# A change to a kernel

A Trainium2 kernel in raw Bass. Each change is traced through the code before it is run; then its result is given, and at the end why.

## The inputs

From the reference program:

~~~python
kernel_name = 'mk_gnn_ffn_d2_gnn_r32_da4e1a'
~~~

The reference program's inputs, by name, type and shape:

~~~text
x: float32 [96, 1024]
src: int32 [1632]
dst: int32 [1632]
edge_type_5: int32 [1632]
L0_gnn_edge_type_weights: float32 [4]
L0_gnn_wq: float32 [1024, 1024]
L0_gnn_bq: float32 [1024]
L0_gnn_wk: float32 [1024, 1024]
L0_gnn_bk: float32 [1024]
L0_gnn_wv: float32 [1024, 1024]
L0_gnn_bv: float32 [1024]
L0_gnn_wiq: float32 [1024, 1024]
L0_gnn_biq: float32 [1024]
L0_gnn_wik: float32 [1024, 1024]
L0_gnn_bik: float32 [1024]
L0_gnn_wiv: float32 [1024, 1024]
L0_gnn_biv: float32 [1024]
L0_gnn_wo: float32 [1024, 1024]
L0_gnn_bo: float32 [1024]
L0_ffn_W_exp: float32 [1024, 4096]
L0_ffn_b_exp: float32 [4096]
L0_ffn_up_weights: float32 [12, 2048, 2, 2]
L0_ffn_up_bias: float32 [4096]
L0_ffn_down_weights: float32 [12, 2048, 2, 2]
L0_ffn_W_con: float32 [4096, 1024]
L0_ffn_b_con: float32 [1024]
L0_ffn_down_bias: float32 [1024]
L1_gnn_rms_w: float32 [1024]
L1_gnn_W_down: float32 [1024, 256]
L1_gnn_Wl: float32 [256, 256]
L1_gnn_Wr: float32 [256, 256]
L1_gnn_att: float32 [4, 64]
L1_gnn_W_up: float32 [256, 1024]
L1_ffn_weight: float32 [1024, 1024]
L1_ffn_disha: float32 [64, 1024]
~~~

## The kernel

This version passes the check below. Parts that the changes do not touch are left out, as marked.

~~~python
from contextlib import ExitStack
import concourse.bass as bass
from concourse import mybir
F32 = mybir.dt.float32
F32R = mybir.dt.float32r
I32 = mybir.dt.int32
BF16 = mybir.dt.bfloat16
ALU = mybir.AluOpType
ACT = mybir.ActivationFunctionType
AX = mybir.AxisListType
P = 128
BANK = 512
T = 96
D = 1024
KD = D // P
HID = 4096
HEADS, HD = 16, 64
E = 1632
ET = (E + P - 1) // P
# ... lines 20 to 24 left out
SLOTS = 3
SLAB = 4096
STAGES = 6
GRP = 64
NT = HID // P
BIG = 1.0e30
LN_EPS, RMS_EPS = 1e-5, 1e-6
GNN = ["q", "k", "iq", "ik", "v", "iv", "o"]
# ... lines 33 to 39 stand in the diff
NSPLIT = 3
STREAM = GNN_SLABS + EXP_SLABS + CON_SLABS
def slot_of(slab):
    return slab % SLOTS if slab < STREAM else (2, 0)[slab - STREAM]
def split_parts(slab):
    if slab < GNN_SLABS:
        return (0, 0, 2, 1, 0, 0, 1, 1, 3, 3, 2, 1, 3, 3)[slab]
    return 3 if slab == STREAM else PARTS
def split_no(slab, part):
    return sum(split_parts(i) for i in range(slab)) + min(part, split_parts(slab) if slab < STREAM + 2 else 0)
# ... lines 50 to 55 left out
def program(nc, A, out):
    with ExitStack() as ctx:
        def sb(name, shape, dt=F32):
            return ctx.enter_context(nc.sbuf_tensor(name, shape, dt))
        def sem(name):
            return ctx.enter_context(nc.semaphore(name))
        ring = sb("ring", [P, SLOTS, SLAB])
# ... lines 63 to 65 left out
        bcs = sb("bcs", [T, D])
# ... lines 67 to 71 left out
        dst_hot = sb("dst_hot", [P, ET, T], F32R)
        loop_hot = sb("loop_hot", [T, T], F32R)
        src_live = sb("src_live", [P, ET, T])
# ... lines 75 to 77 left out
        code = sb("code", [P, ET])
        later = sb("later", [P, ET])
        live = sb("live", [P, ET])
        stands = sb("stands", [P, ET])
        live_code = sb("live_code", [P, ET])
# ... lines 83 to 106 left out
        e_lo = sb("e_lo", [P, LT, H1])
        pooled = sb("pooled", [P, T])
# ... lines 109 to 154 stand in the diff
            ("lr_lo", [T, 2 * G1], F32R),
            ("alpha", [T, 2 * H1, T], F32),
# ... lines 157 to 163 stand in the diff
        fmv, fm_hiv, fm_lov = ([f[:, i, :].rearrange("p (k t) -> p k t", t=T) for i in range(n)]
                               for f, n in ((fm, 3), (fm_hi, 2), (fm_lo, 2)))
        sfm = [small_fm[:, i, :].rearrange("p (k t) -> p k t", t=T) for i in range(3)]
# ... lines 167 to 173 stand in the diff
        down_in, up_in = sem("down_in"), sem("up_in")
# ... lines 175 to 186 stand in the diff
        xT_turned, xT_ready = sem("xT_turned"), sem("xT_ready")
# ... lines 188 to 194 stand in the diff
        shifted, exped = sem("shifted"), sem("exped")
        probs_ready = sem("probs_ready")
# ... lines 197 to 200 left out
        up1_done, up1_read = sem("up1_done"), sem("up1_read")
        up2_turned, up2_fm = sem("up2_turned"), sem("up2_fm")
        up2_done, up2_read0, up2_read1 = sem("up2_done"), sem("up2_read0"), sem("up2_read1")
        act_turned, act_biased, act_fm = sem("act_turned"), sem("act_biased"), sem("act_fm")
        dn1_done, dn1_read0, dn1_read1 = sem("dn1_done"), sem("dn1_read0"), sem("dn1_read1")
# ... lines 206 to 219 left out
        up_done = sem("up_done")
        fin_done, fin_ready = sem("fin_done"), sem("fin_ready")
# ... lines 222 to 231 stand in the diff
            return (ET - 1, 1, P, src_live[:, ET - 1:ET, :]), (ET, 1, T, ident[0:T, None, 0:T])
        def spread_low(engine, c, t0, n, w, hot):
            k = (t0 - 4 * c) * H1
            return engine.tensor_tensor(
# ... lines 236 to 241 stand in the diff
        @block.sync
# ... lines 243 to 280 stand in the diff
            sp.dma_start(ring[:, 0, 2048:3072].rearrange("p (k n) -> p k n", k=2)[:, :, G1:], A["w_r"]).then_inc(down_in, 16)
            sp.wait_ge(lo_ready, split_no(STREAM - SLOTS + 1, PARTS - 1) + 1)
            sp.dma_start(ring[:, 1, 0:2048], A["w_up"]).then_inc(up_in, 16)
            sp.dma_start(ring[0:64, 1, 2048:3072], A["disha"]).then_inc(up_in, 16)
            sp.dma_start(ring[64:128, 1, 2048:3072], A["disha"]).then_inc(up_in, 16)
            sp.wait_ge(lo_ready, split_no(STREAM - 1, PARTS - 1) + 1)
            sp.dma_start(ring[:, 2, :], A["stream"][STREAM]).then_inc(slab_in[2], 16)
            sp.wait_ge(lr_done, 1)
            sp.dma_start(ring[:, 0, :], A["stream"][STREAM + 1]).then_inc(slab_in[0], 16)
            for n in range(2):
                sp.wait_ge(fin_ready, n + 1)
                sp.dma_start(out[:, n * BANK:(n + 1) * BANK], xc[:, n * BANK:(n + 1) * BANK]).then_inc(out_done, 16)
# ... lines 293 to 310 stand in the diff
            nc.gpsimd.affine_select(out=ident[:], in_=ident[:], compare_op=ALU.not_equal, fill=1.0, base=0,
                                    pattern=[[-1, P]], channel_multiplier=1).then_inc(consts, 1)
            def root(n):
                pool.wait_ge(var_ready, n)
                nc.gpsimd.tensor_tensor(rstd[:], mv[:, 1:2], minus_half[:], ALU.pow).then_inc(rstd_ready, 1)
            root(1)
# ... lines 317 to 320 left out
            nc.gpsimd.memset(after[:], 1.0).then_inc(pool_step, 1)
            pool.wait_ge(pool_step, 3)
            nc.gpsimd.affine_select(out=after[:], in_=after[:], compare_op=ALU.is_gt, fill=0.0, base=0,
# ... lines 324 to 394 stand in the diff
            pool.wait_ge(rms_ready, 1)
            nc.gpsimd.tensor_tensor(rms[:], rms[:], rstd[:], ALU.mult).then_inc(rms_ready, 1)
            for c in range(3):
# ... lines 398 to 400 left out
                spread_low(nc.gpsimd, c, *groups(c)[0]).then_inc(rhs_lo_ready, 1)
            root(4)
        @block.scalar
        def _(act):
            act.dma_start(edge_cols[:], A["edge_cols"]).then_inc(edge_in, 16)
            act.dma_start(by_feature[:], A["by_feature"]).then_inc(small_in, 16)
            act.dma_start(etw[:], A["etw"].broadcast_to([T, 4])).then_inc(small_in, 16)
# ... lines 408 to 430 left out
            for j in range(6):
                for n in range(2):
# ... lines 433 to 441 left out
                    to, result = tok[:, j % 2, n * BANK:(n + 1) * BANK], bank[2 * (j % 2) + n][0:T, :]
                    if j in (0, 1, 4):
                        act.wait_ge(rstd_ready, 1)
                        nc.scalar.mul(to, result, rstd[:]).then_inc(tok_ready[j], 1)
                    else:
                        nc.scalar.copy(to, result).then_inc(tok_ready[j], 1)
# ... lines 448 to 454 left out
            def evac_up1(m):
                act.wait_ge(up1_done, m + 1)
                for h in range(2):
                    take_step(by_group, m, 6, h, nc.scalar.copy).then_inc(up1_read, 1)
            for n in range(EXP_SLABS):
# ... lines 460 to 463 left out
                act.wait_ge(part_used, PARTS * (GNN_SLABS + n + 1))
# ... lines 465 to 467 left out
                    act.wait_ge(rstd_ready, 2)
                nc.scalar.mul(tok[:, n % 2, 0:BANK], bank[n % 4][0:T, :], rstd[:]).then_inc(exp_tok, 1)
# ... lines 470 to 476 stand in the diff
            def gelu(c):
                act.wait_ge(act_biased, c + 1)
                g = B1[:, 4 * c:4 * c + 4, :]
                nc.scalar.activation(g, g, ACT.Gelu).then_inc(act_fm, 1)
            def evac_dn1(m):
                act.wait_ge(dn1_done, m + 1)
                take_step(by_group, m, STEP[m], 0, nc.scalar.copy).then_inc(dn1_read0, 1)
            for c in range(8):
                gelu(c)
                if c >= 6:
# ... lines 487 to 492 stand in the diff
                    split_until(GNN_SLABS + EXP_SLABS + c - 2, 3)
                act.wait_ge(dn2_done, c + 1)
                nc.scalar.copy(z_hi[:, 4 * c:4 * c + 4, :],
                               bank[(6, 2)[c % 2]][:, 0:4 * T].rearrange("p (r t) -> p r t", t=T)).then_inc(dn2_read0, 1)
                if c >= 1:
                    split_until(GNN_SLABS + EXP_SLABS + c - 1, 3 if c == 1 else 2)
# ... lines 499 to 501 left out
            nc.scalar.mul(lr_hi[:], bank[7][0:T, :], rms[:]).then_inc(lr_split, 1)
            act.wait_ge(lr_split, 2)
            nc.scalar.mul(tok[:, 1, 0:BANK], bank[7][0:T, :], rms[:]).then_inc(lr_ready, 1)
            for i in range(8):
# ... lines 506 to 510 left out
                nc.scalar.mul(small_fm[:, i % 2, 0:w], bank[i % 4][:, 0:w], 0.2).then_inc(z_scaled, 1)
            act.wait_ge(pair_shift, 1)
            nc.scalar.activation(alpha[:, 0:H1, :], alpha[:, 0:H1, :], ACT.Exp).then_inc(pair_exp, 1)
            split_until(STREAM + 2, 0)
        @block.tensor
        def _(pe):
            def part(i, c, lhs, dst, first, last):
# ... lines 518 to 525 left out
                for k in range(2):
# ... lines 527 to 531 left out
                    if split:
                        nc.tensor.matmul(b, lhs[1][:, tile, :], hi[:, cols], start=start, stop=False)
                        nc.tensor.matmul(b, lhs[1][:, tile, :], lo[:, cols], start=False, stop=False)
                        mm = nc.tensor.matmul(b, lhs[2][:, tile, :], hi[:, cols], start=False, stop=stop)
                    else:
                        mm = nc.tensor.matmul(b, lhs[0][:, tile, :], raw[:, cols], start=start, stop=stop)
# ... lines 538 to 541 left out
            def turn8(src, done, half_ready=None, before=0):
                for c in range(2):
                    if half_ready is not None:
                        pe.wait_ge(half_ready, before + c + 1)
                    for k in range(4):
                        mm = nc.tensor.transpose(bank[4 + c][:, k * T:(k + 1) * T],
# ... lines 548 to 552 left out
            def half(j, n, lhs, parts=range(PARTS)):
# ... lines 554 to 560 left out
            def probs_turn(g):
                pe.wait_ge(probs_ready, g + 1)
                for c in (2 * g, 2 * g + 1):
                    for i in range(4):
                        mm = nc.tensor.transpose(bank[4 + c][0:T, i * T:(i + 1) * T], S3[:, 4 * c + i, :],
# ... lines 566 to 570 left out
            for j in range(6):
# ... lines 572 to 588 left out
                half(j, 1, inputs[j], range(0, 2))
# ... lines 590 to 592 left out
                half(j, 1, inputs[j], range(2, 3))
                if j == 5:
# ... lines 595 to 602 stand in the diff
                    for t in range(ET):
                        mm = nc.tensor.matmul(bank[7][0:T, 0:T], dst_hot[:, t, :].bitcast(F32), src_hot[:, t, :],
                                              start=(t == 0), stop=(t == ET - 1))
                    mm.then_inc(counts_done, 1)
                if j == 4:
                    pe.wait_ge(fm_ready[3], 2)
                    pe.wait_ge(counts_read, 1)
                    for c in range(2):
                        if c == 1:
                            turn(4)
                        for par in range(2):
                            for i in range(4):
                                k = 4 * c + i
                                mm = nc.tensor.matmul(bank[SCORE[c][par]][0:T, i * T:(i + 1) * T],
                                                      fmv[2][64 * par:64 * par + 64, k, :],
                                                      fmv[0][64 * par:64 * par + 64, k, :], start=True, stop=True)
                            mm.then_inc(scores_done, 1)
            for c in range(2):
                pe.wait_ge(tok_ready[5], c + 1)
                pe.wait_ge(probsT_ready, 4)
                for k in range(4 * c, 4 * c + 4):
                    for par in range(2):
                        h = 2 * k + par
                        mm = nc.tensor.matmul(bank[2 + c][64 * par:64 * par + 64, (k - 4 * c) * T:(k - 4 * c + 1) * T],
                                              tok[:, 1, h * HD:(h + 1) * HD], PT[:, par * 8 + k, :],
                                              start=True, stop=True)
                mm.then_inc(attended, 1)
# ... lines 630 to 643 left out
            def exp_turn(n):
                pe.wait_ge(exp_tok, n + 1)
                if n >= 2:
                    pe.wait_ge(exp_fm, n - 1)
                for k in range(4):
# ... lines 649 to 658 stand in the diff
                if m == 0:
# ... lines 660 to 666 stand in the diff
                    exp_turn(n - 1)
                if n >= 3 and n % 2:
# ... lines 669 to 671 left out
            def turn4(c, src, b, done):
                for i in range(4 * c, 4 * c + 4):
                    mm = nc.tensor.transpose(b[:, (i - 4 * c) * T:(i - 4 * c + 1) * T], src[0:T, i * P:(i + 1) * P],
                                             ident[0:T, 0:T])
                mm.then_inc(done, 1)
            pe.wait_ge(up1_read, 8)
            pe.wait_ge(composed, 2)
            def up2(m):
                pe.wait_ge(up2_fm, max(2 * m + 2, 6 * (m % 2)))
# ... lines 681 to 687 stand in the diff
                if c >= 6:
                    pe.wait_ge(up2_fm, c - 5)
                turn4(c, U, bank[UPT[c]], up2_turned)
# ... lines 691 to 696 left out
            def dn1(m):
                pe.wait_ge(act_fm, 2 * m + 2)
                if STEP[m] == 2:
                    pe.wait_ge(act_biased, 6)
# ... lines 701 to 709 stand in the diff
                    pe.wait_ge(act_biased, c - 5)
                turn4(c, V, bank[UPT[c]], act_turned)
# ... lines 712 to 714 left out
                dn1(m)
            pe.wait_ge(dn1_read0, 4)
# ... lines 717 to 729 stand in the diff
                slab = GNN_SLABS + EXP_SLABS + s
                for parts in (range(0, 1), range(1, 2), range(2, 4)):
                    for k in range(2):
                        for c in parts:
                            n = split_no(slab, c)
                            pe.wait_ge(lo_ready, n + 1)
# ... lines 736 to 739 left out
                            mm = nc.tensor.matmul(b, z_lo[:, 4 * s + c, :], hi, start=False, stop=(c == 3))
                            if k == 1:
                                mm.then_inc(part_used, 1)
                            elif c == 3:
                                mm.then_inc(con_half, 1)
# ... lines 745 to 770 left out
            for m in range(2):
                for k in range(KD):
                    mm = nc.tensor.matmul(bank[6][:, m * T:(m + 1) * T], small[:, k * G1 + m * P:k * G1 + (m + 1) * P],
# ... lines 774 to 776 left out
            for k in range(2):
                mm = nc.tensor.matmul(bank[7][0:T, :], sfm[2][:, k, :], small[:, 2048 + k * 512:2048 + (k + 1) * 512],
# ... lines 779 to 782 left out
            def messages(c):
                w = min(BANK, EL - c * BANK)
                for f in range(2):
# ... lines 786 to 788 left out
                    for half, rows in enumerate((lr_hi, lr_lo)):
                        if half == 1 and i == 0:
                            pe.wait_ge(lr_split, 2)
                        for side, hot in enumerate((src_by_node, dst_by_node)):
                            mm = nc.tensor.matmul(bank[i % 4][:, 0:w], rows[:, side * G1 + f * P:side * G1 + (f + 1) * P],
# ... lines 794 to 796 left out
            def logits(c):
# ... lines 798 to 802 left out
                for t in range(4 * c, min(4 * c + 4, LT)):
                    w = P if t < ET else T
                    for f in range(2):
                        mm = nc.tensor.matmul(bank[(5, 7)[c % 2]][0:w, t * H1:(t + 1) * H1],
# ... lines 807 to 809 left out
            def spread(c):
# ... lines 811 to 813 left out
                for t in range(4 * c, min(4 * c + 4, LT)):
                    w, dst = (P, dst_hot[:, t, :]) if t < ET else (T, loop_hot[:])
# ... lines 816 to 869 left out
        def _(dve):
            steps = [0]
            def step(ins):
                steps[0] += 1
                ins.then_inc(dve_step, 1)
                dve.wait_ge(dve_step, steps[0])
# ... lines 876 to 899 left out
            def take_xT(t0, split, scale=None):
                for c in range(2):
                    dve.wait_ge(xT_turned, t0 + c + 1)
                    src = bank[4 + c][:, 0:4 * T].rearrange("p (k t) -> p k t", t=T)
# ... lines 904 to 911 left out
            def take_turn(j, dst, split=None):
                for c in range(2):
                    dve.wait_ge(turned[j], c + 1)
                    src = bank[4 + c][:, 0:4 * T].rearrange("p (k t) -> p k t", t=T)
                    ks = slice(4 * c, 4 * c + 4)
                    b = bias_fm[:, BIAS[j], ks, None].broadcast_to([P, 4, T])
                    ins = nc.vector.tensor_tensor(dst[:, ks, :], src, b, ALU.add)
# ... lines 919 to 942 left out
            nc.vector.tensor_tensor(dst_hot[:], dst_col[:, :, None].broadcast_to([P, ET, T]), nodes,
                                    ALU.is_equal).then_inc(hot_made, 1)
# ... lines 945 to 956 left out
            nc.vector.tensor_tensor(src_hot[:], src_col[:, :, None].broadcast_to([P, ET, T]), nodes,
                                    ALU.is_equal).then_inc(hot_made, 1)
            step(nc.vector.tensor_scalar(live[:], later[:], 0.0, None, ALU.is_equal))
            step(nc.vector.tensor_scalar(code[:], type_col, 0.0, 4.0, ALU.is_equal, ALU.mult))
# ... lines 961 to 968 stand in the diff
                                                op0=ALU.max, op1=ALU.add))
            step(nc.vector.tensor_copy(mtmp[:, 0, :], bank[6][0:T, 0:T]))
            step(nc.vector.tensor_scalar(mtmp[:, 1, :], mtmp[:, 0, :], 0.0, 4.0, ALU.is_equal, ALU.mult))
            step(nc.vector.tensor_tensor(mtmp[:, 1, :], mtmp[:, 1, :], ident[0:T, 0:T], ALU.mult))
            step(nc.vector.tensor_tensor(mtmp[:, 0, :], mtmp[:, 0, :], mtmp[:, 1, :], ALU.add))
# ... lines 974 to 979 left out
            nc.vector.tensor_scalar(absent[:], count[:], 0.0, -BIG, ALU.is_equal, ALU.mult).then_inc(counts_read, 1)
            sub_until(9, 1)
            dve.wait_ge(part_used, PARTS * 6)
            take_turn(3, fmv[0])
            sub_until(10, 2)
            def take_scores(c):
                for par in range(2):
                    dve.wait_ge(scores_done, 2 * c + par + 1)
                    at = (par * 8 + c * 4) * T
                    nc.vector.scalar_tensor_tensor(out=S[:, at:at + 4 * T].rearrange("p (h t) -> p h t", t=T),
# ... lines 990 to 992 left out
                                                   op0=ALU.mult, op1=ALU.add).then_inc(scores_read, 1)
# ... lines 994 to 1005 left out
            for g in range(2):
# ... lines 1007 to 1010 left out
                nc.vector.tensor_tensor(sl, sl, den[:, 8 * g:8 * g + 8, None].broadcast_to([T, 8, T]),
                                        ALU.mult).then_inc(probs_ready, 1)
# ... lines 1013 to 1026 left out
            dve.wait_ge(biased, 1)
            for n in range(2):
                cols = slice(n * BANK, (n + 1) * BANK)
                dve.wait_ge(part_used, PARTS * (13 + n))
                step(nc.vector.tensor_tensor(x[:, cols], x[:, cols], bank[n][0:T, :], ALU.add))
                st = nc.vector.bn_stats(stats[:, n, :], x[:, cols])
                if n == 0:
                    sub_until(14, 2)
            step(st)
# ... lines 1036 to 1068 stand in the diff
            evac_up2(3)
            def evac_dn1(m):
                dve.wait_ge(dn1_done, m + 1)
                take_step(by_group, m, STEP[m], 1, nc.vector.tensor_copy).then_inc(dn1_read1, 1)
            for c in range(8):
                dve.wait_ge(act_turned, c + 1)
                nc.vector.tensor_tensor(B1[:, 4 * c:4 * c + 4, :],
                                        bank[UPT[c]][:, 0:4 * T].rearrange("p (k t) -> p k t", t=T),
                                        upb[:, 4 * c:4 * c + 4, None].broadcast_to([P, 4, T]), ALU.add).then_inc(act_biased, 1)
# ... lines 1078 to 1082 left out
            def split_dn2(c):
                dve.wait_ge(dn2_read0, c + 1)
                nc.vector.tensor_tensor(z_lo[:, 4 * c:4 * c + 4, :],
                                        bank[(6, 2)[c % 2]][:, 0:4 * T].rearrange("p (r t) -> p r t", t=T),
                                        z_hi[:, 4 * c:4 * c + 4, :].bitcast(F32), ALU.subtract).then_inc(dn2_read1, 1)
            sub_until(CON, 2)
            for c in range(8):
                dve.wait_ge(dn2_turned, c + 1)
                if c == 0:
                    dve.wait_ge(dn1_done, 4)
# ... lines 1093 to 1102 left out
            split_dn2(7)
            sub_until(CON + 7, 0)
            sub_until(STREAM, 0)
# ... lines 1106 to 1111 stand in the diff
                step(nc.vector.tensor_tensor(x[:, cols], x[:, cols], bank[n][0:T, :], ALU.add))
                st = nc.vector.bn_stats(stats[:, n, :], x[:, cols])
            step(st)
            center()
            dve.wait_ge(centered, 6)
# ... lines 1117 to 1121 left out
            nc.vector.tensor_scalar(ms[:], ms[:], RMS_EPS, None, ALU.add).then_inc(ms_ready, 1)
# ... lines 1123 to 1143 left out
            def weigh(c):
                dve.wait_ge(e_done, c + 1)
                for t0, n, w, hot in groups(c):
                    logits = bank[(5, 7)[c % 2]][0:w, t0 * H1:(t0 + n) * H1]
                    high, low = (e[0:w, t0:t0 + n, :].rearrange("p t h -> p (t h)") for e in (e_hi, e_lo))
# ... lines 1149 to 1197 left out
            nc.vector.tensor_reduce(pooled[:], xT[:, :, :].rearrange("p k t -> p t k"), AX.X, ALU.add).then_inc(xT_ready, 1)
            sub_until(STREAM + 2, 0)
            for n in range(2):
# ... lines 1201 to 1204 left out
                nc.vector.scalar_tensor_tensor(out=xc[:, cols], in0=bank[2 + n][0:T, :], scalar=rstd[:],
                                               in1=x[:, cols], op0=ALU.mult, op1=ALU.add).then_inc(fin_ready, 1)
def lay_out(i):
# ... lines 1208 to 1217 left out
    con = a["L0_ffn_W_con"].reshape(GRP, NT, 2, D).transpose(2, 0, 1, 3).reshape(P, NT, D)
    slabs += [con[:, 4 * s:4 * s + 4].reshape(P, SLAB) for s in range(CON_SLABS)]
    slabs += halves(a["L1_ffn_weight"].T)
    def coefs(w):
# ... lines 1222 to 1231 stand in the diff
        return np.concatenate([v, np.full(EP - E, -1, v.dtype)])
    att = np.zeros((P, 2, H1), np.float32)
    for h in range(H1):
        att[64 * (h % 2):64 * (h % 2) + 64, h // 2, h] = a["L1_gnn_att"].reshape(H1, 64)[h]
# ... lines 1236 to 1254 left out
def kernel(**inputs):
# ... lines 1256 to 1259 left out
    A = {k: nc.dram_tensor(f"in_{k}", v.shape, mybir.dt.from_np(v.dtype), kind="ExternalInput").ap()
# ... lines 1261 to 1265 left out
~~~

## The check

Each version is built for the chip and then run in the instruction-level simulator with its race detector on. The run must end, and the outputs must be finite and agree with the reference within bounds. A version can fail by a data race, a semaphore race, a deadlock, NaN or inf, wrong values, a read of memory that it has not written, or a refusal by the build. The simulator fills memory that was never written with NaN and refuses most reads of bytes that still belong to an earlier tile. The race detector takes semaphore waits and drains, with what follows from them, as order. Queue order serves between TensorE's matmuls and transposes, except in the row-tile case below; on another engine it does not order a compute instruction's write after an earlier compute instruction's read, whatever the distance. It also counts as data races, when nothing orders them, two engines on one PSUM bank and 32-partition quadrant, reads included; two matmuls from different row tiles of one tiling mode into one bank and quadrant; and two Pool instructions in which different Q7 cores both read or both write the same 16 partitions, the cores being counted from each operand's start partition. A wait on an engine's compute instruction covers its earlier compute instructions. Most reads of SBUF or PSUM bytes last written under another tensor's name are refused, padding included.

## Change 1, to the kernel above

~~~diff
--- before.py
+++ after.py
@@ -33,7 +33,7 @@
 GNN_SLABS = 2 * len(GNN)
 EXP_SLABS = 8
 CON_SLABS = 8
-STAGED = 24
+EARLY = NT * (2 ** STAGES - 2)
 FEATS = 7 * KD + 2 * NT + 2 * H1
 PARTS = 4
 PART = SLAB // PARTS
@@ -109,46 +109,46 @@
         def phase(*tensors):
             with ExitStack() as space:
                 return [space.enter_context(nc.sbuf_tensor(name, shape, dt)) for name, shape, dt in tensors]
-        MIX = (("low{}", [P, NT, P], F32), ("high{}", [P, NT, P], F32))
-        def mixes(n):
-            return [(name.format(n), shape, dt) for name, shape, dt in MIX]
-        mix_low, mix_high, stage, ends, after, fm, fm_hi, fm_lo = phase(
-            *mixes(1),
-            ("stage", [P, HID], F32),
+        MIX = (("up_low{}", [P, NT, GRP]), ("early0{}", [P, EARLY]), ("early1{}", [P, EARLY]),
+               ("up_high{}", [P, NT, GRP]), ("dn_low{}", [P, NT, GRP]), ("dn_high{}", [P, NT, GRP]))
+        def mixes(n, skip=0):
+            return [(name.format(n), shape, F32) for name, shape in MIX[skip:]]
+        up_low, early0, early1, up_high, dn_low, dn_high, ends, after, fm, fm_hi, fm_lo, bias2 = phase(
+            *mixes(""),
             ("ends", [P, 2, EP], F32),
             ("after", [P, EP], BF16),
             ("fm", [P, 3, KD * T], F32),
             ("fm_hi", [P, 2, KD * T], F32R),
-            ("fm_lo", [P, 2, KD * T], F32R))
+            ("fm_lo", [P, 2, KD * T], F32R),
+            ("bias2", [T, D], F32))
+        mix = (up_low, up_high, dn_low, dn_high)
+        early = (early0, early1)
         keys, dst_bc = ends[:, 0, :], ends[:, 1, :]
         junk = dst_bc.bitcast(BF16)[:, 0:EP]
-        _, _, _, src_hot, dst_code, S3 = phase(
+        *_, src_hot, dst_code, S3 = phase(
             *mixes("_1b"),
-            ("stage_1b", [P, HID], F32),
             ("src_hot", [P, ET, T], F32),
             ("dst_code", [P, ET, T], F32),
             ("scores", [T, HEADS, T], F32))
-        _, _, _, PT = phase(
+        *_, PT = phase(
             *mixes("_1c"),
-            ("stage_1c", [P, HID], F32),
             ("probs_by_source", [T, HEADS, T], F32))
-        _, _, V, B0, B1, U, cur_even, cur_odd = phase(
+        *_, B0, B1, U = phase(
             *mixes("_2"),
-            ("V", [P, HID], F32),
             ("B0", [P, NT, T], F32),
             ("B1", [P, NT, T], F32),
-            ("U", [P, HID], F32),
-            ("cur_even", [P, NT * 32], F32),
-            ("cur_odd", [P, NT * 16], F32))
-        by_node, _, z_lo, z_hi = phase(
-            ("by_node", [P, 2, NT * GRP], F32),
-            ("high_2b", [P, NT, P], F32),
+            ("U", [P, HID], F32))
+        V, by_node = phase(
+            ("V", [P, HID], F32),
+            ("by_node", [P, 2, NT * GRP], F32))
+        z_lo, *_, z_hi = phase(
             ("z_lo", [P, HID], F32R),
+            ("between_2b", [P, 2 * EARLY + 4 * NT * GRP - HID], F32),
             ("z_hi", [P, NT, T], F32R))
         z_lo = z_lo[:, 0:NT * T].rearrange("p (n t) -> p n t", t=T)
-        _, hot_by_node, edge_rhs, edge_rhs_lo, lr_hi, lr_lo, alpha, small_fm, msg = phase(
+        hot_by_node, _, edge_rhs, edge_rhs_lo, lr_hi, lr_lo, alpha, small_fm, msg = phase(
+            ("hot_by_node", [P, 2, NT * GRP], F32R),
             ("by_node_3", [P, 2, NT * GRP], F32),
-            ("hot_by_node", [P, 2, NT * GRP], F32R),
             ("edge_rhs", [P, LT, H1, T], F32R),
             ("edge_rhs_lo", [P, 2, 4 * H1, T], F32R),
             ("lr_hi", [T, 2 * G1], F32R),
@@ -157,7 +157,6 @@
             ("small_fm", [P, 3, KD * T], F32),
             ("msg", [P, 2, EL], F32))
         bank = [ctx.enter_context(nc.psum_tensor(f"bank{i}", [P, BANK], F32)) for i in range(8)]
-        rows = mix_high[0:T, :, :].rearrange("p a n -> p (a n)")[:, 0:3 * D].rearrange("p (a n) -> p a n", a=3)
         by_group = U[:, :].rearrange("p (c g x) -> p g x c", g=NT, x=2)
         by_place = V[:, :].rearrange("p (g r x) -> p r x g", r=NT, x=2)
         S = S3[:, :, :].rearrange("p h t -> p (h t)")
@@ -167,7 +166,6 @@
         src_by_node = hot_by_node[0:T, 0, 0:EL]
         dst_by_node = hot_by_node[0:T, 1, 0:EL]
         x_in = sem("x_in")
-        rows_in = sem("rows_in")
         edge_in, ends_in = sem("edge_in"), sem("ends_in")
         small_in = sem("small_in")
         slab_in = [sem(f"slab_in{i}") for i in range(SLOTS)]
@@ -175,12 +173,13 @@
         hi_ready, lo_ready = sem("hi_ready"), sem("lo_ready")
         part_used = sem("part_used")
         coef_in = [sem(f"coef_in{i}") for i in range(4)]
+        bo_in, bias_in, con_biased = sem("bo_in"), sem("bias_in"), sem("con_biased")
+        dn_high_grown = sem("dn_high_grown")
         consts = sem("consts")
         loops_ready = sem("loops_ready")
-        hot_made, pool_hot = sem("hot_made"), sem("pool_hot")
-        composed, zeroed = sem("composed"), sem("zeroed")
-        running, upper_composed = sem("running"), sem("upper_composed")
-        biased, bcs_ready = sem("biased"), sem("bcs_ready")
+        hot_made = sem("hot_made")
+        composed = sem("composed")
+        biased = sem("biased")
         centered = sem("centered")
         var_ready, rstd_ready = sem("var_ready"), sem("rstd_ready")
         ms_ready, rms_ready = sem("ms_ready"), sem("rms_ready")
@@ -188,7 +187,6 @@
         tok_ready = [sem(f"tok_ready_{n}") for n in GNN]
         turned = [sem(f"turned_{n}") for n in GNN]
         fm_ready = [sem(f"fm_ready_{n}") for n in GNN]
-        live_ready = sem("live_ready")
         counts_done, counts_read = sem("counts_done"), sem("counts_read")
         soft_ready = sem("soft_ready")
         scores_done, scores_read = sem("scores_done"), sem("scores_read")
@@ -222,10 +220,9 @@
         out_done = sem("out_done")
         dve_step, act_step, pool_step = sem("dve_step"), sem("act_step"), sem("pool_step")
         block = ctx.enter_context(nc.Block())
-        def take_step(to, m, pair, j, copy):
-            first = 8 * m + 4 * j
-            return copy(to[0:T, first:first + 4, :, :],
-                        bank[pair + j][0:T, :].rearrange("p (n x c) -> p n x c", n=4, x=2))
+        def take_step(to, m, pair, x, copy):
+            return copy(to[0:T, 8 * m:8 * m + 8, x, :],
+                        bank[pair + x][0:T, :].rearrange("p (n c) -> p n c", n=8))
         def groups(c):
             if c < 3:
                 return ((4 * c, 4, P, src_live[:, 4 * c:4 * c + 4, :]),)
@@ -236,6 +233,14 @@
                 edge_rhs_lo[0:w, c % 2, k:k + n * H1, :].rearrange("p (n h) t -> p n h t", h=H1),
                 hot[:, :, None, :].broadcast_to([w, n, H1, T]),
                 e_lo[0:w, t0:t0 + n, :, None].broadcast_to([w, n, H1, T]), ALU.mult)
+        def grow(engine, k, s, groups=slice(0, NT)):
+            n = 2 ** s
+            before, at = NT * (n - 2), NT * (2 * n - 2)
+            cur = early[k % 2][:, before:before + NT * n].rearrange("p (g n) -> p g n", g=NT)
+            to = (early[k % 2][:, at:at + NT * 2 * n].rearrange("p (g n) -> p g n", g=NT)
+                  if s < STAGES - 1 else mix[k])[:, groups, :].rearrange("p g (b n) -> p g b n", b=2)
+            many = groups.stop - groups.start
+            return engine.tensor_tensor(to, cur[:, groups, None, :].broadcast_to([P, many, 2, n]), to, ALU.mult)
         SCORE = ((6, 7), (0, 1))
         STEP = (6, 2, 6, 2)
         UPT = (4, 5, 0, 1, 2, 3, 4, 5)
@@ -243,38 +248,33 @@
         def _(sp):
             def load(i):
                 sp.dma_start(ring[:, i % SLOTS, :], A["stream"][i]).then_inc(slab_in[i % SLOTS], 16)
-            def load_round(r):
-                for s in range(SLOTS):
-                    yield s
-                    sp.dma_start(ring[:, s, :],
-                                 A["stream"][bass.ds(r * SLOTS + s, 1)].rearrange("o p n -> (o p) n")
-                                 ).then_inc(slab_in[s], 16)
+            def coef(k):
+                sp.dma_start(early[k % 2][:], A["coef"][k, :, 0:EARLY]).then_inc(coef_in[k], 16)
+                sp.dma_start(mix[k][:, :, :].rearrange("p g n -> p (g n)"), A["coef"][k, :, EARLY:]).then_inc(coef_in[k], 16)
             sp.dma_start(x[:], A["x"]).then_inc(x_in, 16)
             for i in range(SLOTS):
                 load(i)
-            rounds = GNN_SLABS // SLOTS
-            with sp.Fori(1, rounds + 1) as r:
-                for s in load_round(r):
-                    sp.wait_ge(part_used, (r * SLOTS + s - SLOTS + 1) * PARTS)
-            for i in range((rounds + 1) * SLOTS, GNN_SLABS + SLOTS):
-                sp.wait_ge(part_used, (i - SLOTS + 1) * PARTS)
+            sp.dma_start(bcs[:], A["rows"][0:1, :].broadcast_to([T, D])).then_inc(bo_in, 16)
+            for i in range(SLOTS, STREAM):
+                if i - SLOTS < GNN_SLABS:
+                    sp.wait_ge(part_used, (i - SLOTS + 1) * PARTS)
+                else:
+                    sp.wait_ge(lo_ready, split_no(i - SLOTS, PARTS - 1) + 1)
                 load(i)
-            def split_round(r):
-                for s in load_round(r):
-                    sp.wait_ge(lo_ready, (r * SLOTS + s - SLOTS - GNN_SLABS + 1) * PARTS + split_no(GNN_SLABS, 0))
-            start = GNN_SLABS + SLOTS
-            for i in range(start, -(-start // SLOTS) * SLOTS):
-                sp.wait_ge(lo_ready, split_no(i - SLOTS, PARTS - 1) + 1)
-                load(i)
-            with sp.Fori(-(-start // SLOTS), STAGED // SLOTS) as r:
-                split_round(r)
-            sp.wait_ge(composed, 4)
-            load(STAGED)
-            for i in range(STAGED + 1, STAGED + SLOTS):
-                sp.wait_ge(lo_ready, split_no(i - SLOTS, PARTS - 1) + 1)
-                load(i)
-            with sp.Fori(STAGED // SLOTS + 1, STREAM // SLOTS) as r:
-                split_round(r)
+                if i == 5:
+                    coef(0)
+                if i == 8:
+                    coef(1)
+                if i == 10:
+                    sp.wait_ge(biased, 1)
+                    sp.dma_start(bcs[:], A["rows"][1:2, :].broadcast_to([T, D])).then_inc(bias_in, 16)
+                    sp.dma_start(bias2[:], A["rows"][2:3, :].broadcast_to([T, D])).then_inc(bias_in, 16)
+                if i == 20:
+                    sp.wait_ge(composed, 1)
+                    coef(2)
+                if i == 24:
+                    sp.wait_ge(composed, 2)
+                    coef(3)
             sp.wait_ge(lo_ready, split_no(STREAM - SLOTS, PARTS - 1) + 1)
             sp.dma_start(ring[:, 0, 0:2048], A["w_down"]).then_inc(down_in, 16)
             sp.dma_start(ring[:, 0, 2048:3072].rearrange("p (k n) -> p k n", k=2)[:, :, 0:G1], A["w_l"]).then_inc(down_in, 16)
@@ -293,18 +293,6 @@
             sp.wait_ge(out_done, 32)
         @block.gpsimd
         def _(pool):
-            stages = [stage] * 3 + [ring[:, STAGED % SLOTS, :]]
-            def coefs(k):
-                src = A["coef"][k]
-                stage = stages[k]
-                for s in range(STAGES):
-                    rows = 2 ** (STAGES + 1 - s)
-                    width = NT * 2 ** (s + 1)
-                    at = NT * (2 ** (s + 1) - 2)
-                    row_src = src[s].rearrange("(r f) -> r f", r=rows)
-                    pool.dma_start(stage[:, at:at + width],
-                                   row_src[:, None, :].broadcast_to([rows, 2 ** s, width])
-                                   ).then_inc(coef_in[k], 16)
             nc.gpsimd.memset(ident[:], 0.0).then_inc(pool_step, 1)
             nc.gpsimd.memset(minus_half[:], -0.5).then_inc(pool_step, 1)
             pool.wait_ge(pool_step, 2)
@@ -324,71 +312,21 @@
                                     pattern=[[1, EP]], channel_multiplier=-1).then_inc(consts, 1)
             pool.wait_ge(slab_in[2], 16)
             pool.dma_start(ends[:, :, :].bitcast(I32), A["ends"][None, :, :].broadcast_to([P, 2, EP])).then_inc(ends_in, 16)
-            pool.wait_ge(slab_in[7 % SLOTS], 16 * (7 // SLOTS + 1))
-            pool.dma_start(rows, A["rows"][None, :, :].broadcast_to([T, 3, D])).then_inc(rows_in, 16)
-            nc.gpsimd.memset(mix_low[:, :, :].rearrange("p n c -> p (n c)"), 0.0).then_inc(zeroed, 1)
-            pool.wait_ge(hot_made, 2)
-            pool.wait_ge(live_ready, 1)
-            nc.gpsimd.tensor_tensor(src_live[:], src_hot[:], stands[:, :, None].broadcast_to([P, ET, T]),
-                                    ALU.mult).then_inc(pool_hot, 1)
-            nc.gpsimd.tensor_tensor(dst_code[:], dst_hot[:].bitcast(F32), live_code[:, :, None].broadcast_to([P, ET, T]),
-                                    ALU.mult).then_inc(pool_hot, 1)
-            pool.wait_ge(rows_in, 16)
+            pool.wait_ge(bo_in, 16)
             pool.wait_ge(centered, 2)
-            nc.gpsimd.tensor_tensor(x[:], x[:], rows[:, 0, :], ALU.add).then_inc(biased, 1)
-            nc.gpsimd.tensor_tensor(bcs[:], rows[:, 1, :], rows[:, 2, :], ALU.add).then_inc(bcs_ready, 1)
-            pool.wait_ge(biased, 1)
-            pool.wait_ge(bcs_ready, 1)
-            nc.gpsimd.memset(mix_high[:, :, :].rearrange("p n c -> p (n c)"), 0.0).then_inc(zeroed, 1)
-            pool.wait_ge(slab_in[9 % SLOTS], 16 * (9 // SLOTS + 1))
-            coefs(0)
-            done = 3
-            for k in range(4):
-                mix = (mix_low, mix_high)[k % 2]
-                pool.wait_ge(coef_in[k], 16 * STAGES)
-                cur = stages[k][:, 0:NT * 2].rearrange("p (g n) -> p g n", g=NT)
-                for s in range(1, STAGES):
-                    n = 2 ** s
-                    at = NT * (2 * n - 2)
-                    coef = stages[k][:, at:at + NT * 2 * n].rearrange("p (g b n) -> p g b n", g=NT, b=2)
-                    if s < STAGES - 1:
-                        dst = (cur_even, cur_odd)[s % 2][:, 0:NT * 2 * n]
-                        new = dst.rearrange("p (g b n) -> p g b n", g=NT, b=2)
-                        ins = nc.gpsimd.tensor_tensor(new, cur[:, :, None, :].broadcast_to([P, NT, 2, n]), coef, ALU.mult)
-                        if k == 2 and s == STAGES - 2:
-                            ins.then_inc(running, 1)
-                            pool.wait_ge(running, 1)
-                        else:
-                            ins.then_inc(pool_step, 1)
-                            done += 1
-                            pool.wait_ge(pool_step, done)
-                        cur = dst.rearrange("p (g n) -> p g n", g=NT)
-                        continue
-                    if k < 2:
-                        pool.wait_ge(zeroed, k + 1)
-                    if k == 2:
-                        pool.wait_ge(lo_ready, split_no(STAGED - SLOTS, PARTS - 1) + 1)
-                        coefs(3)
-                        pool.wait_ge(up1_done, 4)
-                    if k == 3:
-                        pool.wait_ge(up2_done, 4)
-                    for h in range(1 if k == 2 else 2):
-                        hs = slice(64 * h, 64 * h + 64)
-                        new = mix[hs, :, 64 * h:64 * h + 64].rearrange("p g (b n) -> p g b n", b=2)
-                        ins = nc.gpsimd.tensor_tensor(new, cur[hs, :, None, :].broadcast_to([64, NT, 2, n]),
-                                                      coef[hs], ALU.mult)
-                        if h == 0 and k != 2:
-                            ins.then_inc(pool_step, 1)
-                            done += 1
-                            pool.wait_ge(pool_step, done)
-                    ins.then_inc(composed, 1)
-                    pool.wait_ge(composed, k + 1)
-                if k < 2:
-                    coefs(k + 1)
-                if k == 0:
-                    root(2)
-                if k == 2:
-                    pool.wait_ge(upper_composed, 1)
+            nc.gpsimd.tensor_tensor(x[:], x[:], bcs[:], ALU.add).then_inc(biased, 1)
+            root(2)
+            pool.wait_ge(coef_in[3], 32)
+            pool.wait_ge(lo_ready, split_no(GNN_SLABS + EXP_SLABS, 0))
+            for s in range(1, STAGES):
+                grow(nc.gpsimd, 3, s).then_inc(dn_high_grown, 1)
+                if s < STAGES - 1:
+                    pool.wait_ge(dn_high_grown, s)
+            pool.wait_ge(bias_in, 32)
+            pool.wait_ge(centered, 4)
+            nc.gpsimd.tensor_tensor(x[:], x[:], bcs[:], ALU.add).then_inc(pool_step, 1)
+            pool.wait_ge(pool_step, 4)
+            nc.gpsimd.tensor_tensor(x[:], x[:], bias2[:], ALU.add).then_inc(con_biased, 1)
             root(3)
             pool.wait_ge(ms_ready, 1)
             nc.gpsimd.tensor_tensor(rms[:], ms[:], minus_half[:], ALU.pow).then_inc(rms_ready, 1)
@@ -470,7 +408,7 @@
             evac_up1(2)
             evac_up1(3)
             act.wait_ge(composed, 3)
-            act.wait_ge(upper_composed, 1)
+            act.wait_ge(dn_high_grown, 1)
             for m in range(4):
                 act.wait_ge(up2_done, m + 1)
                 take_step(by_place, m, STEP[m], 0, nc.scalar.copy).then_inc(up2_read0, 1)
@@ -487,6 +425,7 @@
                     evac_dn1(c - 6)
             evac_dn1(2)
             evac_dn1(3)
+            act.wait_ge(dn_high_grown, STAGES - 1)
             act.dma_start(by_node[0:T, :, 0:EP].bitcast(I32), A["ends"][None, :, :].broadcast_to([T, 2, EP])).then_inc(idx_in, 16)
             for c in range(8):
                 if c >= 2:
@@ -595,8 +534,7 @@
                     probs_turn(1)
                 half(j, 1, inputs[j], range(3, PARTS))
                 if j == 3:
-                    pe.wait_ge(hot_made, 2)
-                    pe.wait_ge(pool_hot, 2)
+                    pe.wait_ge(hot_made, 3)
                     for t in range(ET):
                         nc.tensor.matmul(bank[6][0:T, 0:T], src_hot[:, t, :], dst_code[:, t, :],
                                          start=(t == 0), stop=(t == ET - 1))
@@ -649,10 +587,12 @@
                     mm = nc.tensor.transpose(bank[4 + n % 2][:, k * T:(k + 1) * T],
                                              tok[:, n % 2, k * P:(k + 1) * P], ident[0:T, 0:T])
                 mm.then_inc(exp_turned, 1)
-            def first_step(m, fm_in, mix, pair):
+            def first_step(m, fm_in, by, pair):
                 for g in range(8):
-                    mm = nc.tensor.matmul(bank[pair + g // 4][0:T, (g % 4) * P:(g % 4 + 1) * P],
-                                          fm_in[:, 8 * m + g, :], mix[:, 8 * m + g, :], start=True, stop=True)
+                    for x in range(2):
+                        half = slice(64 * x, 64 * x + 64)
+                        mm = nc.tensor.matmul(bank[pair + x][0:T, g * GRP:(g + 1) * GRP],
+                                              fm_in[half, 8 * m + g, :], by[half, 8 * m + g, :], start=True, stop=True)
                 return mm
             def up1(m):
                 pe.wait_ge(exp_fm, 2 * m + 2)
@@ -660,7 +600,7 @@
                     pe.wait_ge(composed, 1)
                 else:
                     pe.wait_ge(up1_read, 2 * m)
-                first_step(m, B1, mix_low, 6).then_inc(up1_done, 1)
+                first_step(m, B1, up_low, 6).then_inc(up1_done, 1)
             for n in range(EXP_SLABS):
                 expand(n)
                 if n >= 1:
@@ -681,7 +621,7 @@
                 if m >= 2:
                     pe.wait_ge(up2_read0, m - 1)
                     pe.wait_ge(up2_read1, m - 1)
-                first_step(m, B0, mix_high, STEP[m]).then_inc(up2_done, 1)
+                first_step(m, B0, up_high, STEP[m]).then_inc(up2_done, 1)
             for c in range(8):
                 if c < 2:
                     pe.wait_ge(exp_fm, 8)
@@ -701,9 +641,8 @@
                 if m >= 2:
                     pe.wait_ge(dn1_read0, m - 1)
                     pe.wait_ge(dn1_read1, m - 1)
-                first_step(m, B1, mix_low, STEP[m]).then_inc(dn1_done, 1)
+                first_step(m, B1, dn_low, STEP[m]).then_inc(dn1_done, 1)
             pe.wait_ge(composed, 3)
-            pe.wait_ge(upper_composed, 1)
             pe.wait_ge(up2_fm, 8)
             for c in range(8):
                 if c >= 6:
@@ -717,13 +656,15 @@
             pe.wait_ge(dn1_read1, 4)
             def dn2(c):
                 if c == 0:
-                    pe.wait_ge(composed, 4)
+                    pe.wait_ge(dn_high_grown, STAGES - 1)
                 pe.wait_ge(dn2_fm, c + 1)
                 if c >= 2:
                     pe.wait_ge(dn2_read1, c - 1)
                 for i in range(4):
-                    mm = nc.tensor.matmul(bank[(6, 2)[c % 2]][:, i * T:(i + 1) * T],
-                                          mix_high[:, 4 * c + i, :], B1[:, 4 * c + i, :], start=True, stop=True)
+                    for x in range(2):
+                        half = slice(64 * x, 64 * x + 64)
+                        mm = nc.tensor.matmul(bank[(6, 2)[c % 2]][half, i * T:(i + 1) * T],
+                                              dn_high[half, 4 * c + i, :], B1[half, 4 * c + i, :], start=True, stop=True)
                 mm.then_inc(dn2_done, 1)
             def contract_last(s):
                 pe.wait_ge(dn2_read1, s + 1)
@@ -961,8 +902,12 @@
             step(nc.vector.tensor_tensor(code[:], code[:], type_col, ALU.add))
             step(nc.vector.tensor_tensor(stands[:], src_col, dst_col, ALU.not_equal))
             step(nc.vector.tensor_tensor(stands[:], stands[:], live[:], ALU.mult))
-            nc.vector.tensor_tensor(live_code[:], live[:], code[:], ALU.mult).then_inc(live_ready, 1)
+            step(nc.vector.tensor_tensor(live_code[:], live[:], code[:], ALU.mult))
+            dve.wait_ge(hot_made, 2)
+            nc.vector.tensor_tensor(dst_code[:], dst_hot[:].bitcast(F32), live_code[:, :, None].broadcast_to([P, ET, T]),
+                                    ALU.mult).then_inc(hot_made, 1)
             sub_until(9, 0)
+            nc.vector.tensor_tensor(src_live[:], src_hot[:], stands[:, :, None].broadcast_to([P, ET, T]), ALU.mult)
             dve.wait_ge(counts_done, 1)
             dve.wait_ge(soft_ready, 1)
             step(nc.vector.scalar_tensor_tensor(out=sp_t[:, 3, :], in0=etw[:], scalar=0.0, in1=sp_t[:, 2, :],
@@ -1036,33 +981,42 @@
             center()
             take_xT(2, True)
             sub_until(15, 0)
-            dve.wait_ge(bcs_ready, 1)
-            step(nc.vector.tensor_tensor(x[:], x[:], bcs[:], ALU.add))
+            def compose(k, s, *groups):
+                if s == 1:
+                    dve.wait_ge(coef_in[k], 32)
+                ins = grow(nc.vector, k, s, *groups)
+                if s < STAGES - 1:
+                    step(ins)
+                elif groups[0].stop == NT:
+                    ins.then_inc(composed, 1)
             for n in range(EXP_SLABS):
                 sub_until(GNN_SLABS + min(n + 2, EXP_SLABS), 2)
                 dve.wait_ge(exp_turned, n + 1)
                 nc.vector.tensor_tensor(B1[:, 4 * n:4 * n + 4, :],
                                         bank[4 + n % 2][:, 0:4 * T].rearrange("p (k t) -> p k t", t=T),
                                         bexp[:, 4 * n:4 * n + 4, None].broadcast_to([P, 4, T]), ALU.add).then_inc(exp_fm, 1)
+                k = n // 4
+                if n % 4 == 0:
+                    for s in (1, 2, 3):
+                        compose(k, s)
+                elif n % 4 == 1:
+                    compose(k, 4)
+                    compose(k, 5, slice(0, NT // 4))
+                elif n % 4 == 2:
+                    compose(k, 5, slice(NT // 4, NT))
+                elif n == 7:
+                    for s in (1, 2, 3, 4):
+                        compose(2, s)
+            compose(2, 5, slice(0, NT))
+            dve.wait_ge(composed, 3)
+            dve.wait_ge(dn_high_grown, 1)
             def evac_up2(m):
                 dve.wait_ge(up2_done, m + 1)
                 take_step(by_place, m, STEP[m], 1, nc.vector.tensor_copy).then_inc(up2_read1, 1)
-            dve.wait_ge(running, 1)
-            dve.wait_ge(up1_done, 4)
-            n = GRP // 2
-            at = NT * (2 * n - 2)
-            nc.vector.tensor_tensor(
-                mix_low[64:128, :, 64:128].rearrange("p g (b n) -> p g b n", b=2),
-                cur_even[64:128, :].rearrange("p (g n) -> p g n", g=NT)[:, :, None, :].broadcast_to([64, NT, 2, n]),
-                stage[64:128, at:at + NT * 2 * n].rearrange("p (g b n) -> p g b n", g=NT, b=2), ALU.mult
-            ).then_inc(upper_composed, 1)
             for c in range(8):
                 dve.wait_ge(up2_turned, c + 1)
                 nc.vector.tensor_copy(B0[:, 4 * c:4 * c + 4, :],
                                       bank[UPT[c]][:, 0:4 * T].rearrange("p (k t) -> p k t", t=T)).then_inc(up2_fm, 1)
-                if c == 6:
-                    dve.wait_ge(composed, 3)
-                    dve.wait_ge(upper_composed, 1)
                 if c >= 6:
                     evac_up2(c - 6)
             evac_up2(2)
@@ -1106,6 +1060,7 @@
             for n in range(2):
                 cols = slice(n * BANK, (n + 1) * BANK)
                 if n == 0:
+                    dve.wait_ge(con_biased, 1)
                     dve.wait_ge(con_half, 1)
                 else:
                     dve.wait_ge(part_used, PARTS * STREAM)
@@ -1222,10 +1177,11 @@
         low, high = [], []
         for s in range(STAGES):
             v = w[s].reshape(NT, 2, 2 ** (5 - s), 2 ** s, 2, 2)
-            low.append(v.transpose(1, 2, 5, 0, 4, 3).reshape(-1))
+            low.append(v.transpose(1, 2, 5, 0, 4, 3))
             v = w[s + 6].reshape(2 ** (5 - s), 2 ** s, NT, 2, 2, 2)
-            high.append(v.transpose(3, 0, 5, 2, 4, 1).reshape(-1))
-        return [np.stack(low), np.stack(high)]
+            high.append(v.transpose(3, 0, 5, 2, 4, 1))
+        return [np.concatenate([np.repeat(v.reshape(2 ** (STAGES + 1 - s), -1), 2 ** s, axis=0)
+                                for s, v in enumerate(half)], axis=1) for half in (low, high)]
     def by_feature(v, k):
         return v.reshape(k, P).T
     def edge_list(v):
~~~

### Trace

1. Hunks in order.
 - Constants: `STAGED` goes, `EARLY = NT * (2 ** STAGES - 2)` comes.
 - Phases: the two 128-wide mixes and `stage` become `up_low`, `early0`, `early1`, `up_high`, `dn_low`, `dn_high`. `bias2` joins phase 1, `V` moves to offset 0 with `by_node`, and `z_lo` moves to offset 0.
 - Semaphores: `bo_in`, `bias_in`, `con_biased` and `dn_high_grown` are new; `rows_in`, `pool_hot`, `zeroed`, `running`, `upper_composed`, `bcs_ready` and `live_ready` go.
 - `take_step` takes one bank per x; `grow` is new.
 - SP: straight loops, coefficient loads, and row broadcasts to `bcs` and `bias2`.
 - Pool: hot products, memsets and most composing go; it keeps `grow(3)` and the bias adds.
 - ACT: waits on `dn_high_grown`.
 - PE: K=64 halves in `first_step` and `dn2`, and `hot_made` 3.
 - DVE: makes `dst_code` and `src_live`, composes k=0..2, waits `con_biased`.
 - Host: coefficients are repeated per row.

2. Coefficient sizes. `EARLY` is 32*62 = 1984. The host concatenates widths 32*2^(s+1) for s=0..5, which is 4032 = 1984 + 2048, and each stage has 2^(7-s) rows repeated 2^s times, so 128 rows. The two loads of `coef(k)` match and raise `coef_in[k]` to 32.

3. `grow` by hand. At s=1, `cur` is 0:64 and `to` 64:192. At s=3, n=8, `cur` is 192:448 and `to` 448:960. At s=4, `cur` is 448:960 and `to` 960:1984, the end of the tensor. At s=5, `cur` is 960:1984 and `to` is `mix[k]`, [P,32,64], multiplied in place. The bytes of `to` come from the DMA under the same name. Each s<5 is followed by `step` on DVE or `pool.wait_ge(dn_high_grown, s)` on Pool.

4. Could the loads deadlock? SP waits `composed` 1 at i=20 after loading slab 20. DVE reaches it at n=2, after `sub_until(18, 2)`, which needs slabs up to 18. `composed` 2 comes at n=6 and needs slabs up to 22, while SP has loaded 24. `composed` 3 needs `coef_in[2]`, issued at i=20. Pool's wait for `split_no(22, 0)` needs splits of slabs 0..21 only. No cycle shows in the printed lines.

5. Row tiles. `first_step` sends rows 0:64 into `bank[pair]` and rows 64:128 into `bank[pair + 1]`, so the two row tiles never share a bank. In `dn2` they share a bank, but outputs go to partitions 0:64 and 64:128, which are different quadrants. The Trainium skill's PSUM page puts the collision at bank and quadrant, so these stay apart. `take_step` reads 8x64 values from one bank per x, agreeing with the layout `first_step` writes.

6. Is the hot work ordered after leaving Pool? `dst_code` reads `live_code` after `step` and `dst_hot` after `hot_made` 2, then makes it 3, which PE awaits. `src_live` has no increment of its own, but later DVE steps cover it, including its read of `src_hot` before `PT` reuses those bytes.

7. Overlaps at the bottom of the phases, in bytes per partition: `up_low` 0..8192, `early0` ..16128, `early1` ..24064, `up_high` ..32256, `dn_low` ..40448, `dn_high` ..48640. `V` covers 0..16384, reaching 256 bytes into `early1`. Those are the 64 values that Pool's s=1 step for k=3 reads, and both writers of `V` await `dn_high_grown` 1. `composed` 3 covers the `early0` reads, and `up2_done` covers PE's `up_low` reads. `by_node` covers 16384..32768, and its DMA waits `dn_high_grown` 5, after `evac_dn1(3)`. These close.

8. Overlaps above 48640: which later tensor lies on `bias2`? Lines 20 to 24 are left out, and EP is there; 13 tiles of 128 edges with padding `EP - E` gives 1664. Relative to 48640, `ends` takes 13312, `after` 3328 (to 16640), `fm` 9216 (to 25856), `fm_hi` 6144 (to 32000), `fm_lo` 6144 (to 38144). So `bias2` is 38144..42240. In phase "_2", `B0` is 0..12288, `B1` ..24576 and `U` 24576..40960. `U` covers the first 2816 bytes of `bias2`, its columns 0..703. Even EP = 1632 would start `bias2` at 37824, still inside `U`.

9. Is `bias2` dead before `U` is written? It is loaded at i=10 with `.then_inc(bias_in, 16)`. Its reader is Pool's `tensor_tensor(x[:], x[:], bias2[:], ALU.add)`, which stands after `pool.wait_ge(coef_in[3], 32)`. That load is issued at i=24 after `composed` 2, DVE's n=6.
 `U` is written by ACT's `evac_up1(m)` through `by_group`, on partitions 0:T. With `p (c g x) -> p g x c`, each call strides 64 elements across all of `U`, so even m=0 hits the shared bytes. `up1(0)` needs only `composed` 1 and `exp_fm` 2. PE takes it around n=3, before `exp_turn(6)`, on which `composed` 2 depends.

10. Could some wait order them? `bias_in` is awaited by Pool alone, late, and Pool's next signal is `con_biased`, awaited by DVE alone near the contraction. ACT's first new wait, `act.wait_ge(dn_high_grown, 1)`, comes after `evac_up1(3)`, and precedes Pool's read anyway. Later slab loads on SP's queue do not help: the DMA page says completion is not FIFO per issuing engine. So ACT's `U` write is unordered with the DMA's `bias2` write, and unordered with Pool's later read.

11. Consequence of that placement. When Pool does read `bias2`, its first columns most likely hold `U`'s values, which would be refused as another tensor's bytes, or else give wrong biases. The earlier event, though, is ACT's write over bytes whose DMA no engine ahead of ACT has awaited.

12. Weighing. Composition, row tiles, hot products and the low overlaps hold in the printed lines. The fault is `bias2` under `U`. The unordered pair is met first, at `evac_up1(0)`, so a data race is the likely report; the foreign-bytes read by Pool is the second candidate. The remaining doubt is the unprinted EP.

Verdict before the run: it fails with a data race (chance of passing: 8 in 100).

### Result

The version failed with a data race.

~~~text
RaceCondition: Single-core race (core 0)
READ(bias2) without proper synchronization with prior op WRITE(U) which is Activation instruction #89, but this READ is only synchronized with Activation instructions through #87.
Prior Instruction I-405 : ACT TensorCopy wait:S[up1_done]>=3 out=[dt.float32@U_set+32:[[4096, 96], [2, 8], [64, 64]]] in=[dt.float32@bank6_set:[[512, 96], [1, 512]]]  update:S[up1_read]++1
Current Instruction I-178 :  PL TensorTensor wait:S[pool_step]>=4 out=[dt.float32@x_set:[[1024, 96], [1, 1024]]] in=[dt.float32@x_set:[[1024, 96], [1, 1024]], dt.float32@bias2_set:[[1024, 96], [1, 1024]]] op=AluOpType.add  update:S[con_biased]++1
~~~

## Trying a fix

Steps 8 to 11 found this: `bias2` lies under `U`. Activation #89, m=2 of `evac_up1` at `U`+32, precedes Pool's `con_biased` add unordered; that add is ordered only through #87. Merely ordering them would leave overwritten biases, so `bias2` moves behind `U`.

~~~diff
--- before.py
+++ after.py
@@ -114,5 +114,5 @@
         def mixes(n, skip=0):
             return [(name.format(n), shape, F32) for name, shape in MIX[skip:]]
-        up_low, early0, early1, up_high, dn_low, dn_high, ends, after, fm, fm_hi, fm_lo, bias2 = phase(
+        up_low, early0, early1, up_high, dn_low, dn_high, ends, after, fm, fm_hi, fm_lo = phase(
             *mixes(""),
             ("ends", [P, 2, EP], F32),
@@ -120,6 +120,5 @@
             ("fm", [P, 3, KD * T], F32),
             ("fm_hi", [P, 2, KD * T], F32R),
-            ("fm_lo", [P, 2, KD * T], F32R),
-            ("bias2", [T, D], F32))
+            ("fm_lo", [P, 2, KD * T], F32R))
         mix = (up_low, up_high, dn_low, dn_high)
         early = (early0, early1)
@@ -134,9 +133,10 @@
             *mixes("_1c"),
             ("probs_by_source", [T, HEADS, T], F32))
-        *_, B0, B1, U = phase(
+        *_, B0, B1, U, bias2 = phase(
             *mixes("_2"),
             ("B0", [P, NT, T], F32),
             ("B1", [P, NT, T], F32),
-            ("U", [P, HID], F32))
+            ("U", [P, HID], F32),
+            ("bias2", [T, D], F32))
         V, by_node = phase(
             ("V", [P, HID], F32),
~~~

`bias2` now spans 89600..93696, above `U` and, with EP likely 1664, above `fm_lo`, which ends at 86784. The old phase "_2" reached 96256 bytes, so the space should suffice. Only `msg` of the last phase likely covers it, and its writers should follow `con_biased`. The remaining risk is a second fault behind the first, such as `hot_by_node` over `z_lo`, whose writer is not printed. Chance of passing: 80 in 100.

The patched version passed the check.

The run confirms that giving `bias2` bytes that `U` does not cover cures the fault; the patched version was not run on a chip. That `msg` covers the new place, and that its writers follow `con_biased`, rests on left-out lines. All bytes for the change's buffers still fit, and nothing of the change is lost except room: phase "_2" ends 4096 bytes later. "Merely ordering them would leave overwritten biases" is too broad: Pool could fold `bias2` into `bcs` early, with ACT waiting for that before `evac_up1(0)`.

## Why change 1 failed

Tensors of overlaid phases share bytes, so every write through the later tensor to shared bytes must be ordered after the last read of those bytes through the earlier one. That follows from the code's layout and the check's demand for waits. In the earlier kernel, Pool folded the bias rows out of `mix_high` into `bcs`, and `U` could not reach them. A chip would likely be harmed: `evac_up1` calls overwrite biases before Pool uses them (not run).

The trace in hindsight. The forecast was right, and steps 8 to 10 decided it. Step 10's "unordered with Pool's later read" is the reported pair, for m=2; for any `U` write up to #87 it is too broad, since the message does order the read behind those. Step 10 also calls `con_biased` Pool's next signal after `bias_in`; the first add's `pool_step` comes between, though only Pool awaits it in the printed lines.

Step 12 is false in "met first, at `evac_up1(0)`": the message names `evac_up1(2)`, with Pool's read as the second access.

Step 10's race of the DMA against `U` was not reported, and the message does not say why. The step is too quick in "Later slab loads on SP's queue do not help": the DMA page gives no order by issuing queue, but it says that each engine's semaphore write lands after that engine's earlier writes. The `bias2` load on 96 partitions and a slab load on 128 should each use all 16 engines by that page's rule, so the full count of a later slab covers the `bias2` load.

Step 4 rests on the left-out body of `sub_until`, and step 9's "around n=3" on left-out lines. EP's definition is unseen, but the overlap holds for 1632 too.

Step 11's refusal was not seen in a run; it would come from the same overlap, which the patched version lacks.

To carry over. When a change adds a buffer to one of several overlaid phases and reads it late, add up its byte range against every later phase, and check that each overlapping write is ordered after that last read.
